# A change to a kernel

A Trainium2 kernel in raw Bass. Each change is traced through the code before it is run; then its result is given, and at the end why.

## The inputs

From the reference program:

~~~python
kernel_name = 'mk_vit_tower_cls_d1_tok_img768_r4_d9675c'
~~~

The reference program's inputs, by name, type and shape:

~~~text
x: float32 [128, 3, 64, 64]
cls_tok: float32 [1, 1, 192]
L0_tok_proj_weight: float32 [192, 3, 32, 32]
L0_tok_proj_bias: float32 [192]
L0_tok_pinv: float32 [256, 1024]
L0_attn_w_qkv: float32 [192, 576]
L0_attn_b_qkv: float32 [576]
L0_attn_w_out: float32 [192, 192]
L0_attn_b_out: float32 [192]
L0_ffn_in_weight: float32 [768, 192]
L0_ffn_in_bias: float32 [768]
L0_ffn_out_weight: float32 [768, 192]
~~~

## The kernel

This version passes the check below. Parts that the changes do not touch are left out, as marked.

~~~python
from contextlib import ExitStack
import concourse.bass as bass
from concourse import mybir
F32 = mybir.dt.float32
F32R = mybir.dt.float32r
ALU = mybir.AluOpType
ACT = mybir.ActivationFunctionType
AX = mybir.AxisListType
P = 128
E = 192
EH = E // 2
HEADS, DK = 12, 16
HH = HEADS // 2
B, C, PIX = 128, 3, 256
OLD = 1024
NP, NT = 16, 17
GB = 16
G = B // GB
GT = GB * NP
TILES = GT // P
CW = 2 * GB
QT = GB * NT
QW = QT + 32 - NT
SB = 8
STEPS = GB // SB
HK = HH * NT
HID = 768
HC = HID // P
XC = C * PIX // P
OC = OLD // P
EPS = 1e-5
SCALE = DK ** -0.5
WARM = 2
def vit_tower(nc, xt, wt, pinvt, pbias, cls, wqkv, bqkv, bv, wout, bout, win, bin_, w2, ident, hmask, v_dram, vcls_dram,
              out_p, out_c):
    with ExitStack() as ctx:
        def sb(name, shape, dt=F32):
            return ctx.enter_context(nc.sbuf_tensor(name, shape, dt))
        def pb(name):
            return ctx.enter_context(nc.psum_tensor(name, [P, 512], F32))
        def sem(name):
            return ctx.enter_context(nc.semaphore(name))
# ... lines 43 to 64 left out
        hb_s = sb("hb_s", [P, 4, TILES, E])
# ... lines 66 to 71 left out
        xn2 = sb("xn2", [P, TILES + 1, E])
        xs1 = sb("xs1", [P, TILES, 2, E], F32R)
        xs2 = sb("xs2", [P, TILES + 1, 2, E], F32R)
        xT1 = sb("xT1", [P, 3, GT + CW], F32R)
        xT2 = sb("xT2", [P, 3, GT + P], F32R)
# ... lines 77 to 89 left out
        cT = sb("cT", [EH, 2, 2, GT])
        cTc = sb("cTc", [EH, 2, B])
        h2 = sb("h2", [P, 2, TILES, E])
# ... lines 93 to 97 left out
        d_ps = [pb("d0"), pb("d1"), pb("d2"), pb("d3")]
        s_ps, a_ps = pb("s_ps"), pb("a_ps")
        v_ps = [pb("v0"), pb("v1")]
        fold_ps = [s_ps, a_ps, v_ps[0], v_ps[1]]
        def qkv_bank(p, f):
            return d_ps[(2, 3, 0 if p else 1)[f]]
        def half_bank(p, f, m):
            bank = (s_ps, a_ps)[f] if p == 0 and m == 1 else qkv_bank(p, f)
            return bank[:, 0:GT + CW] if p == 0 else bank[:, m * GT:(m + 1) * GT]
        def attn_bank(s):
            return v_ps[0] if s == 1 else a_ps
        def turn_bank(p, t):
            return d_ps[t + (2 if p else 0)]
        def ffn_bank(g, f):
            return d_ps[(3, 2 if g == G - 2 else 0, 1)[f]]
        w_in = [sem(f"w_in{k}") for k in range(OC)]
        x_in = [sem("x_in0"), sem("x_in1")]
        cls_in, small_in, wqkv_in, late_in, win_in = map(sem, ("cls_in", "small_in", "wqkv_in", "late_in", "win_in"))
        v_in = [sem("v_in0"), sem("v_in1")]
        v_stored, vcls_stored, vcls_in = map(sem, ("v_stored", "vcls_stored", "vcls_in"))
        out_done = [sem("out_done0"), sem("out_done1"), sem("out_done2")]
        pe_fold, pe_embed, pe_t1, pe_qk, pe_v, pe_s, pe_pt, pe_pv, pe_ct, pe_o, pe_t2, pe_f1, pe_f2 = map(sem, (
            "pe_fold", "pe_embed", "pe_t1", "pe_qk", "pe_v", "pe_s", "pe_pt", "pe_pv", "pe_ct", "pe_o", "pe_t2",
            "pe_f1", "pe_f2"))
        pe_cls_t = sem("pe_cls_t")
        act_x1, act_qk, act_exp, act_pt, act_ct, act_x2, act_g, act_hi1, act_hi2, act_w = map(sem, (
            "act_x1", "act_qk", "act_exp", "act_pt", "act_ct", "act_x2", "act_g", "act_hi1", "act_hi2", "act_w"))
        act_cls_x, act_cls_hi = map(sem, ("act_cls_x", "act_cls_hi"))
        dve_fold, dve_h, dve_xn, dve_lo, dve_k, dve_val, dve_sub, dve_cx, dve_h2, dve_xn2, dve_lo2, dve_out = map(sem, (
            "dve_fold", "dve_h", "dve_xn", "dve_lo", "dve_k", "dve_val", "dve_sub", "dve_cx", "dve_h2", "dve_xn2",
            "dve_lo2", "dve_out"))
        dve_ve, dve_chain, dve_cls_xn, dve_cls_lo, dve_cls_val, dve_init, dve_w = map(sem, (
            "dve_ve", "dve_chain", "dve_cls_xn", "dve_cls_lo", "dve_cls_val", "dve_init", "dve_w"))
        pool_rstd, pool_hb, pool_zero, pool_w = map(sem, ("pool_rstd", "pool_hb", "pool_zero", "pool_w"))
        ITER = range(-2, G + 1)
# ... lines 133 to 143 left out
        def _(sp):
            def load_x(g):
                if g >= 2:
                    sp.wait_ge(pe_embed, TILES * (g - 1))
                sp.dma_start(x_s[:, g % 2], xt[g]).then_inc(x_in[g % 2], 16)
# ... lines 149 to 162 left out
            def place_v(g):
                sp.wait_ge(dve_val, g + 1)
                sp.dma_start(v_dram[g].rearrange("(t p) e -> p t e", p=P), v_tok[:]).then_inc(v_stored, 16)
                if g >= 2:
                    sp.wait_ge(pe_pv, STEPS * (g - 1))
                sp.wait_ge(v_stored, 16 * (g + 1))
                for h in range(HH):
# ... lines 170 to 195 left out
        def _(pe):
            def mm(out, lhsT, rhs, start, stop):
                return pe.matmul(out, lhsT, rhs, start=start, stop=stop)
            def split_product(out, hi, lo, cols, xT, n):
                mm(out, hi[:, 0, cols], xT[:, 0, 0:n], True, False)
                mm(out, lo[:, 0, cols], xT[:, 0, 0:n], False, False)
                mm(out, lo[0:E - P, 1, cols], xT[0:E - P, 1, 0:n], False, False)
                mm(out, hi[:, 1, cols], xT[:, 1, 0:n], False, False)
                return mm(out, hi[:, 2, cols], xT[:, 2, 0:n], False, True)
            def fold(k):
                pe.wait_ge(w_in[k], 32 if k % 2 == 0 else 16)
                for ph in range(2):
                    for n in range(2):
                        last = mm(fold_ps[2 * ph + n][:, 0:288], pinv_s[:, k, ph * P:(ph + 1) * P],
                                  wt_s[:, k, n * 288:(n + 1) * 288], k == 0, k == OC - 1)
                        if k == OC - 1:
                            last.then_inc(pe_fold, 1)
            def embed(g, t, bank):
                if t == 0:
                    pe.wait_ge(x_in[g % 2], 16 * (g // 2 + 1))
                for c in range(XC):
                    last = mm(bank[:, 0:E], x_s[:, g % 2, c, t * P:(t + 1) * P], wf[:, c % 2, c // 2, :],
                              c == 0, c == XC - 1)
                last.then_inc(pe_embed, 1)
            def turn(bank, xs, t):
                src = xs[:, t].rearrange("p a e -> p (a e)")
                for c in range(3):
                    last = pe.transpose(bank[:, c * P:(c + 1) * P].bitcast(F32R), src[:, c * P:(c + 1) * P], id_r[:, :])
                return last
            def project_v(bank, t, at):
                cols, tok = slice(2 * E, 3 * E), slice(t * P, (t + 1) * P if t < TILES else GT + CW)
                out = bank[0:tok.stop - tok.start, at:at + E]
                x0, x1, x2 = (xT1[:, c, tok] for c in range(3))
                mm(out, x0, wqkv_hi[:, 0, cols], True, False)
                mm(out, x0, wqkv_lo[:, 0, cols], False, False)
                mm(out, xT1[0:E - P, 1, tok], wqkv_lo[0:E - P, 1, cols], False, False)
                mm(out, x1, wqkv_hi[:, 1, cols], False, False)
                return mm(out, x2, wqkv_hi[:, 2, cols], False, True)
            def project(g, f):
                n = GT + (CW if g == 0 else 0)
                for m in range(2):
                    last = split_product(half_bank(g, f, m)[0:EH, :], wqkv_hi, wqkv_lo,
                                         slice(f * E + m * EH, f * E + (m + 1) * EH), xT1, n)
                return last
            def scores(s):
                g = s // STEPS
                pe.wait_ge(dve_k, g + 1)
                pe.wait_ge(act_qk, 2 * g + 2)
                if s >= 1:
                    pe.wait_ge(dve_sub, s)
                for tl in range(2):
                    for j in range(4):
                        b = (s % STEPS) * SB + tl * 4 + j
                        for hf in range(2):
                            last = mm(s_ps[32 * j:32 * j + 32, tl * 204 + hf * HK:tl * 204 + (hf + 1) * HK],
                                      qT[:, g % 2, hf, b * NT:b * NT + 32], kbd[:, g % 2, hf, b, :], True, True)
                last.then_inc(pe_s, 1)
            def p_transposes(s):
                pe.wait_ge(act_exp, s + 1)
                if s >= 2:
                    pe.wait_ge(act_ct, s)
                for tl in range(2):
                    for hf in range(2):
                        last = pe.transpose(attn_bank(s)[0:HK, (tl * 2 + hf) * P:(tl * 2 + hf + 1) * P],
                                            pexp[:, tl, hf * HK:(hf + 1) * HK], id_s[:, :])
                last.then_inc(pe_pt, 1)
            def pv(s):
                g = s // STEPS
                pe.wait_ge(act_pt, s + 1)
                if s % STEPS == 0:
                    pe.wait_ge(v_in[g % 2], 16 * 2 * HH * (g // 2 + 1))
                if s == 0:
                    pe.wait_ge(vcls_in, 16 * HH)
                for tl in range(2):
                    for hf in range(2):
                        for j in range(4):
                            last = mm(attn_bank(s)[32 * j:32 * j + 32, tl * E + hf * EH:tl * E + (hf + 1) * EH],
                                      pT[:, s % 2, tl, hf, 32 * j:32 * j + 32],
                                      vbd[:, g % 2, (s % STEPS) * SB + tl * 4 + j, hf, :], True, True)
                last.then_inc(pe_pv, 1)
            def c_transposes(s):
                pe.wait_ge(dve_cx, s + 1)
                for tl in range(2):
                    for hf in range(2):
                        last = pe.transpose(attn_bank(s)[0:EH, (hf * 2 + tl) * P:(hf * 2 + tl + 1) * P],
                                            cx[:, tl, hf * EH:(hf + 1) * EH], id_s[:, :])
                last.then_inc(pe_ct, 1)
            def out_proj(bank, lhs, t):
                for kc in range(2):
                    last = mm(bank[:, 0:E], lhs[:, kc, t * P:(t + 1) * P], wout_s[:, kc, :], kc == 0, kc == 1)
                last.then_inc(pe_o, 1)
            def ffn1(bank, f):
                for m in range(2):
                    last = split_product(bank[:, m * GT:(m + 1) * GT], win_hi, win_lo,
                                         slice((2 * f + m) * P, (2 * f + m + 1) * P), xT2, GT)
                last.then_inc(pe_f1, 1)
            def ffn2(bank, t):
                for c in range(HC):
                    last = mm(bank[:, 0:E], gl[:, c, t * P:(t + 1) * P], w2_s[:, c, :], c == 0, c == HC - 1)
                last.then_inc(pe_f2, 1)
# ... lines 296 to 300 left out
            pe.wait_ge(dve_cls_lo, 1)
            turn(d_ps[0], xs1, 0).then_inc(pe_cls_t, 1)
            fold(4)
            fold(5)
            pe.wait_ge(act_cls_x, 1)
            pe.wait_ge(dve_w, 1)
            project_v(d_ps[2], TILES, 0).then_inc(pe_v, 1)
            fold(6)
            fold(7)
            pe.wait_ge(dve_fold, 4)
            def project_group(p, f):
                pe.wait_ge(act_x1, p + 1)
                if f < 2 and p == 0:
                    pe.wait_ge(dve_h, 2 * TILES)
                if f < 2:
                    project(p, f).then_inc(pe_qk, 1)
                else:
                    for t in range(TILES):
                        last = project_v(qkv_bank(p, f), t, t * E)
                    last.then_inc(pe_v, 1)
            def embed_group(a, t):
                if t == 0 and a >= 3:
                    pe.wait_ge(dve_h2, TILES * (a - 2))
                if a == 0:
                    pe.wait_ge(dve_cls_val, 1)
                if a == 2 and t == 1:
                    pe.wait_ge(dve_val, 1)
                embed(a, t, d_ps[t + (2 if a == 1 else 0)])
            def turn_group(p):
                pe.wait_ge(dve_lo, p + 1)
                if p == 0:
                    pe.wait_ge(dve_h, TILES)
                if p >= 3:
                    pe.wait_ge(dve_out, TILES * (p - 2))
                turn(turn_bank(p, 0), xs1, 0)
                turn(turn_bank(p, 1), xs1, 1).then_inc(pe_t1, 1)
            def second_ffn(e, t):
                if t == 0:
                    pe.wait_ge(act_g, 3 * e + 3)
                ffn2(d_ps[2 + t], t)
            for a in range(2):
                for t in range(TILES):
                    embed_group(a, t)
            turn_group(0)
            for f in (2, 1, 0):
                project_group(0, f)
            for i in range(G):
                prj, emb, fin = i + 1 < G, i + 2 < G, i >= 1
                p, a, d = i + 1, i + 2, i - 1
                s0, s1 = STEPS * i, STEPS * i + 1
                if i == 0:
                    embed_group(a, 0)
                scores(s0)
                if i == 0:
                    embed_group(a, 1)
                if i >= 2:
                    second_ffn(i - 2, 0)
                    if i < G - 1:
                        second_ffn(i - 2, 1)
                if fin:
                    if d == 0:
                        pe.wait_ge(late_in, 16 * 3)
                    pe.wait_ge(act_ct, STEPS * (d + 1))
                    pe.wait_ge(act_g, 3 * d)
                    out_proj(d_ps[0], cT[:, d % 2], 0)
                    out_proj(d_ps[1], cT[:, d % 2], 1)
                if prj:
                    turn_group(p)
                p_transposes(s0)
                if i == G - 1:
                    second_ffn(i - 2, 1)
                if emb and i >= 1:
                    embed_group(a, 0)
                if i == 0:
                    project_group(p, 1)
                    scores(s1)
                    pe.wait_ge(dve_h, TILES * a + 1)
                    project_group(p, 2)
                    p_transposes(s1)
                    project_group(p, 0)
                if i == G - 2:
                    project_group(p, 1)
                pv(s0)
                if i >= 1:
                    scores(s1)
                if emb and i >= 1:
                    embed_group(a, 1)
                if fin:
                    pe.wait_ge(dve_lo2, d + 1)
                    turn(v_ps[0], xs2, 0)
                    turn(v_ps[1], xs2, 1).then_inc(pe_t2, 1)
                c_transposes(s0)
                if emb and i >= 1:
                    project_group(p, 1)
                    pe.wait_ge(dve_h, TILES * a + 1)
                if prj and i >= 1:
                    project_group(p, 2)
                if i >= 1:
                    p_transposes(s1)
                if prj and i >= 1:
                    project_group(p, 0)
                if i == G - 1:
                    pe.wait_ge(act_ct, s0 + 1)
                    out_proj(d_ps[0], cT[:, i % 2], 0)
                    pe.wait_ge(dve_out, TILES * d)
                if fin and not emb:
                    pe.wait_ge(act_x2, d + 1)
                    if prj:
                        pe.wait_ge(act_qk, 2 * p + 1)
                    ffn1(d_ps[3], 0)
                pv(s1)
                if fin and emb:
                    pe.wait_ge(act_x2, d + 1)
                    if d == 0:
                        pe.wait_ge(pool_w, 1)
                    pe.wait_ge(act_qk, 2 * p + 1)
                    ffn1(d_ps[3], 0)
                if fin:
                    if prj:
                        pe.wait_ge(dve_val, p + 1)
                    if not emb:
                        ffn1(ffn_bank(d, 1), 1)
                c_transposes(s1)
                if fin:
                    if emb:
                        ffn1(ffn_bank(d, 1), 1)
                        pe.wait_ge(dve_h, TILES * a + 2)
                    ffn1(d_ps[1], 2)
                if i == G - 1:
                    pe.wait_ge(dve_lo2, G)
                    turn(d_ps[0], xs2, 2).then_inc(pe_t2, 1)
            def early_ffn(bank, chunks):
                for n, c in enumerate(chunks):
                    last = split_product(bank[:, n * P:(n + 1) * P], win_hi, win_lo, slice(c * P, (c + 1) * P),
                                         xT2[:, :, GT:GT + P], P)
                last.then_inc(pe_f1, 1)
            pe.wait_ge(act_ct, STEPS * G)
            out_proj(s_ps, cT[:, (G - 1) % 2], 1)
            out_proj(a_ps, cTc, 0)
            second_ffn(G - 2, 0)
            pe.wait_ge(act_x2, G)
            early_ffn(v_ps[0], range(4))
            early_ffn(v_ps[1], range(4, HC))
            pe.wait_ge(dve_lo2, G + 1)
            turn(d_ps[0], xs2, 0)
            turn(s_ps, xs2, 1).then_inc(pe_t2, 1)
            second_ffn(G - 2, 1)
            pe.wait_ge(act_g, 3 * (G - 1) + 2)
            ffn2(d_ps[1], 2)
            pe.wait_ge(act_x2, G + 1)
            pe.wait_ge(dve_out, TILES * (G - 1))
            for f in range(3):
                ffn1((d_ps[2], d_ps[3], a_ps)[f], f)
            for f in range(3):
                pe.wait_ge(act_g, 3 * (G - 1) + 2 + f + 1)
                for c in (2 * f, 2 * f + 1):
                    for t in range(2):
# ... lines 458 to 461 left out
        def _(act):
            act.dma_start(hcls[:], cls.partition_broadcast(P)).then_inc(cls_in, 16)
            act.dma_start(wqkv_raw[:], wqkv).then_inc(wqkv_in, 16)
            for dst, src in ((id_s[:], ident), (mask_s[:], hmask), (bqkv_s[:], bqkv),
                             (pbias_s[:], pbias.partition_broadcast(P)), (bout_s[:], bout.partition_broadcast(P)),
                             (bv_s[:], bv.partition_broadcast(P))):
                act.dma_start(dst, src).then_inc(small_in, 16)
            def exp(s):
                act.wait_ge(dve_sub, s + 1)
                if s >= 1:
                    act.wait_ge(pe_pt, s)
                act.activation(pexp[:], ssub[:], ACT.Exp, scale=SCALE).then_inc(act_exp, 1)
            def p_out(s):
                act.wait_ge(pe_pt, s + 1)
                act.activation(pT[:, s % 2].rearrange("p a b q -> p (a b q)"), attn_bank(s)[0:HK, :], ACT.Copy).then_inc(act_pt, 1)
            def c_out(s):
                g = s // STEPS
                act.wait_ge(pe_ct, s + 1)
                if s % STEPS == 0 and g >= 2:
                    act.wait_ge(pe_o, TILES * (g - 1))
                src = attn_bank(s)[0:EH, :].rearrange("p (h b q) -> p h b q", h=2, q=32)
                dst = cT[:, g % 2, :, (s % STEPS) * P:(s % STEPS + 1) * P].rearrange("p h (b q) -> p h b q", q=NP)
                act.activation(dst, src[:, :, :, 0:NP], ACT.Copy)
                act.activation(cTc[:, :, s * SB:(s + 1) * SB], src[:, :, :, NP], ACT.Copy).then_inc(act_ct, 1)
            def with_bias(f, m, src, dst):
                return act.activation(dst, src, ACT.Identity, bias=bqkv_s[:, 2 * f + m:2 * f + m + 1])
            def images(f, r, m):
                return (qT[:, r, m, 0:QT], kT[:, m, :])[f].rearrange("p (b t) -> p b t", t=NT)
            def qk_out(g, f):
                act.wait_ge(pe_qk, 2 * g + (1 if f == 1 else 2))
                if f == 0 and g >= 2:
                    act.wait_ge(pe_s, STEPS * (g - 1))
                if f == 1 and g >= 1:
                    act.wait_ge(dve_k, g)
                for m in range(2):
                    bank = half_bank(g, f, m)[0:EH, :]
                    last = with_bias(f, m, bank[:, 0:GT].rearrange("p (b t) -> p b t", t=NP),
                                     images(f, g % 2, m)[:, :, 0:NP])
                    if g == 0:
                        for r in range(2 if f == 0 else 1):
                            last = with_bias(f, m, bank[:, GT:GT + GB], images(f, r, m)[:, :, NP])
                last.then_inc(act_qk, 1)
            def turn_out(bank, xT, t):
                return act.activation(xT[:, :, t * P:(t + 1) * P],
                                      bank[:, 0:3 * P].rearrange("p (c t) -> p c t", c=3), ACT.Copy)
            def high(xs, xn, n, at=0):
                return act.activation(xs[:, at:at + n, 0, :], xn[:, at:at + n, :], ACT.Copy)
            def gelu(g, f):
                act.wait_ge(pe_f1, 3 * g + f + 1)
                if f == 0 and g >= 1:
                    act.wait_ge(pe_f2, TILES * g)
                for m in range(2):
                    last = act.activation(gl[:, 2 * f + m, 0:GT], ffn_bank(g, f)[:, m * GT:(m + 1) * GT],
                                          ACT.Gelu, bias=bin_s[:, 2 * f + m:2 * f + m + 1])
                last.then_inc(act_g, 1)
            act.wait_ge(small_in, 16 * 6)
            act.activation(id_r[:], id_s[:], ACT.Copy)
            act.wait_ge(dve_cls_xn, 1)
            high(xs1, xn1, 1).then_inc(act_cls_hi, 1)
            act.wait_ge(wqkv_in, 16)
            act.activation(wqkv_hi[:], wqkv_raw[:], ACT.Copy).then_inc(act_w, 1)
# ... lines 523 to 525 left out
            act.wait_ge(dve_init, 2)
            def turned_1(p):
                act.wait_ge(pe_t1, p + 1)
                if p >= 1:
                    act.wait_ge(pe_qk, 2 * p)
                    act.wait_ge(pe_v, p + 1)
                for t in range(TILES):
                    last = turn_out(turn_bank(p, t), xT1, t)
                last.then_inc(act_x1, 1)
            def high_1(a):
                act.wait_ge(dve_xn, a + 1)
                if a >= 1:
                    act.wait_ge(pe_t1, a)
                high(xs1, xn1, TILES).then_inc(act_hi1, 1)
            high_1(0)
            turned_1(0)
            high_1(1)
            qk_out(0, 1)
            qk_out(0, 0)
            for i in range(G):
                prj, emb, fin = i + 1 < G, i + 2 < G, i >= 1
                p, a, d = i + 1, i + 2, i - 1
                s0, s1 = STEPS * i, STEPS * i + 1
                exp(s0)
                if prj:
                    turned_1(p)
                p_out(s0)
                if i == 0:
                    qk_out(p, 1)
                    high_1(a)
                if i == 1:
                    act.wait_ge(win_in, 16)
                    act.activation(win_hi[:], win_raw, ACT.Copy).then_inc(act_w, 1)
                if fin:
                    act.wait_ge(dve_xn2, d + 1)
                    if d >= 1:
                        act.wait_ge(pe_t2, d)
                    high(xs2, xn2, TILES).then_inc(act_hi2, 1)
                if i == G - 2:
                    qk_out(p, 1)
                exp(s1)
                if i == 0:
                    p_out(s1)
                    qk_out(p, 0)
                if fin:
                    act.wait_ge(pe_t2, d + 1)
                    if d >= 1:
                        act.wait_ge(pe_f1, 3 * d)
                    turn_out(v_ps[0], xT2, 0)
                    turn_out(v_ps[1], xT2, 1).then_inc(act_x2, 1)
                c_out(s0)
                if emb and i >= 1:
                    qk_out(p, 1)
                if i >= 1:
                    p_out(s1)
                if emb and i >= 1:
                    high_1(a)
                if prj and i >= 1:
                    qk_out(p, 0)
                if i == G - 1:
                    act.wait_ge(dve_xn2, G)
                    high(xs2, xn2, 1, at=2).then_inc(act_hi2, 1)
                if i == 0:
                    c_out(s1)
                if fin:
                    if d == 0:
                        act.wait_ge(late_in, 16 * 3)
                    gelu(d, 0)
                    if not emb:
                        gelu(d, 1)
                    c_out(s1)
                    if emb:
                        gelu(d, 1)
                    gelu(d, 2)
            act.wait_ge(pe_t2, G)
            turn_out(d_ps[0], xT2, 2).then_inc(act_x2, 1)
            act.wait_ge(dve_xn2, G + 1)
            act.wait_ge(pe_t2, G - 1)
            high(xs2, xn2, 2).then_inc(act_hi2, 1)
            for bank, part in ((v_ps[0], range(4)), (v_ps[1], range(4, HC))):
                act.wait_ge(pe_f1, 3 * (G - 1) + (1 if part[0] == 0 else 2))
                for n, c in enumerate(part):
                    last = act.activation(gl[:, c, GT:GT + P], bank[:, n * P:(n + 1) * P], ACT.Gelu,
                                          bias=bin_s[:, c:c + 1])
                last.then_inc(act_g, 1)
            act.wait_ge(pe_t2, G + 1)
            act.wait_ge(pe_f1, 3 * (G - 1))
            turn_out(d_ps[0], xT2, 0)
            turn_out(s_ps, xT2, 1).then_inc(act_x2, 1)
            act.wait_ge(pe_f2, TILES * (G - 1))
            for f in range(3):
                act.wait_ge(pe_f1, 3 * (G - 1) + 2 + f + 1)
                for m in range(2):
                    last = act.activation(gl[:, 2 * f + m, 0:GT], (d_ps[2], d_ps[3], a_ps)[f][:, m * GT:(m + 1) * GT],
                                          ACT.Gelu, bias=bin_s[:, 2 * f + m:2 * f + m + 1])
                last.then_inc(act_g, 1)
        @block.vector
        def _(dve):
            linked = [0]
            def link(ins):
                linked[0] += 1
                ins.then_inc(dve_chain, 1)
                dve.wait_ge(dve_chain, linked[0])
            def stats(src, ln, n, at=0):
                for t in range(at, at + n):
                    link(dve.bn_stats(st[:, ln, t, :], src(t)))
                for t in range(at, at + n):
                    ins = dve.bn_aggr(mv[:, ln, t, :], st[:, ln, t, :])
                link(ins)
                dve.tensor_scalar(ve[:, ln, at:at + n], mv[:, ln, at:at + n, 1], EPS, None,
                                  ALU.add).then_inc(dve_ve, 1)
            def normalise(src, dst, ln, n, what, at=0):
                dve.wait_ge(pool_rstd, nth[what])
                for t in range(at, at + n):
                    ins = dve.tensor_scalar(dst[:, t, :], src(t), mv[:, ln, t, 0:1], rstd[:, ln, t:t + 1],
                                            ALU.subtract, ALU.mult)
                return ins
            def low(xs, xn, n, at=0):
                return dve.tensor_tensor(xs[:, at:at + n, 1, :], xn[:, at:at + n, :],
                                         xs[:, at:at + n, 0, :].bitcast(F32), ALU.subtract)
            def softmax_top(s):
                dve.wait_ge(pe_s, s + 1)
                sc = s_ps[:, 0:2 * HEADS * NT].rearrange("p (h k) -> p h k", k=NT)
                link(dve.tensor_reduce(smax[:], sc, AX.X, ALU.max))
                if s >= 1:
                    dve.wait_ge(act_exp, s)
                dve.tensor_tensor(ssub[:].rearrange("p a (h k) -> p (a h) k", k=NT), sc,
                                  smax[:].unsqueeze(2).to_broadcast([P, 2 * HEADS, NT]),
                                  ALU.subtract).then_inc(dve_sub, 1)
            def softmax_sum(s):
                dve.wait_ge(act_exp, s + 1)
                link(dve.tensor_reduce(ssum[:], pexp[:].rearrange("p a (h k) -> p (a h) k", k=NT), AX.X, ALU.add))
                dve.reciprocal(rinv[:], ssum[:]).then_inc(dve_chain, 1)
                linked[0] += 1
                return linked[0]
            def context(s, summed):
                dve.wait_ge(pe_pv, s + 1)
                dve.wait_ge(dve_chain, summed)
                if s >= 1:
                    dve.wait_ge(pe_ct, s)
                dve.tensor_tensor(cx[:].rearrange("p a (h d) -> p (a h) d", d=DK),
                                  attn_bank(s)[:, 0:2 * E].rearrange("p (h d) -> p h d", d=DK),
                                  rinv[:].unsqueeze(2).to_broadcast([P, 2 * HEADS, DK]),
                                  ALU.mult).then_inc(dve_cx, 1)
            def masks(g):
                dve.wait_ge(act_qk, 2 * g + 1)
                if g >= 2:
                    dve.wait_ge(pe_s, STEPS * (g - 1))
                for h in range(HH):
                    ins = dve.tensor_scalar(
                        kbd[:, g % 2, :, :, h * NT:(h + 1) * NT].rearrange("p a b t -> p (a b) t"),
                        kT[:].rearrange("p a (b t) -> p (a b) t", t=NT), mask_s[:, h:h + 1], None, ALU.mult)
                ins.then_inc(dve_k, 1)
            def values(g):
                dve.wait_ge(pe_v, g + 2)
                if g >= 1:
                    dve.wait_ge(v_stored, 16 * g)
                dve.tensor_tensor(v_tok[:], qkv_bank(g, 2)[:, 0:TILES * E].rearrange("p (t e) -> p t e", e=E),
                                  bv_s[:].unsqueeze(1).to_broadcast([P, TILES, E]), ALU.add).then_inc(dve_val, 1)
            dve.memset(cT[:, 0].rearrange("p h t -> p (h t)"), 0.0).then_inc(dve_init, 1)
            dve.memset(mhalf[:], -0.5)
            for r in range(2):
# ... lines 688 to 691 left out
            stats(lambda t: hcls[:], 0, 1)
            normalise(lambda t: hcls[:], xn1, 0, 1, ("cls", 0)).then_inc(dve_cls_xn, 1)
            dve.wait_ge(act_cls_hi, 1)
            low(xs1, xn1, 1).then_inc(dve_cls_lo, 1)
            dve.wait_ge(act_w, 1)
            dve.tensor_tensor(wqkv_lo[:], wqkv_raw[:, 0:2], wqkv_hi[:, 0:2].bitcast(F32),
                              ALU.subtract).then_inc(dve_w, 1)
            dve.wait_ge(small_in, 16 * 6)
            dve.wait_ge(pe_v, 1)
            dve.tensor_tensor(vcls[:], d_ps[2][0:CW, 0:E], bv_s[0:CW, :], ALU.add).then_inc(dve_cls_val, 1)
            for n in range(4):
                dve.wait_ge(pe_fold, n + 1)
                dve.tensor_copy(wf[:, n // 2].rearrange("p c e -> p (c e)")[:, (n % 2) * 288:(n % 2 + 1) * 288],
                                fold_ps[n][:, 0:288]).then_inc(dve_fold, 1)
            def embedded(a, t):
                dve.wait_ge(pe_embed, TILES * a + t + 1)
                if a >= 1 and t == 0:
                    dve.wait_ge(pool_hb, a)
                dve.tensor_tensor(h_s[:, t, :], d_ps[t + (2 if a == 1 else 0)][:, 0:E], pbias_s[:],
                                  ALU.add).then_inc(dve_h, 1)
            def norm_stats_1(a):
                dve.wait_ge(dve_h, TILES * (a + 1))
                stats(lambda t: h_s[:, t, :], 0, TILES)
            def norm_1(a):
                if a >= 1:
                    dve.wait_ge(act_hi1, a)
                normalise(lambda t: h_s[:, t, :], xn1, 0, TILES, ("ln1", a)).then_inc(dve_xn, 1)
            def low_1(a):
                dve.wait_ge(dve_xn, a + 1)
                dve.wait_ge(act_hi1, a + 1)
                low(xs1, xn1, TILES).then_inc(dve_lo, 1)
            def finished(e, t):
                if e >= 2 and t == 0:
                    dve.wait_ge(out_done[e % 2], 16 * (e // 2))
                dve.wait_ge(pe_f2, TILES * e + t + 1)
                dve.tensor_tensor(os_[:, e % 2, t, :], d_ps[2 + t][:, 0:E], h2[:, e % 2, t, :],
                                  ALU.add).then_inc(dve_out, 1)
            for t in range(TILES):
                embedded(0, t)
# ... lines 731 to 734 left out
                embedded(1, t)
            norm_stats_1(1)
            norm_1(1)
            values(0)
            masks(0)
            low_1(1)
            for i in range(G):
                prj, emb, fin = i + 1 < G, i + 2 < G, i >= 1
                p, a, d = i + 1, i + 2, i - 1
                s0, s1 = STEPS * i, STEPS * i + 1
                if i == 0:
                    embedded(a, 0)
                softmax_top(s0)
                if i == 0:
                    embedded(a, 1)
                if i >= 2:
                    finished(i - 2, 0)
                summed = softmax_sum(s0)
                if 2 <= i < G - 1:
                    finished(i - 2, 1)
                if i == 0:
                    norm_stats_1(a)
                    norm_1(a)
                    softmax_top(s1)
                    masks(p)
                    values(p)
                if fin:
                    dve.wait_ge(pool_hb, d + 1)
                    for t in range(TILES):
                        dve.wait_ge(pe_o, TILES * d + t + 1)
                        dve.tensor_tensor(h2[:, d % 2, t, :], d_ps[t][:, 0:E], hb_s[:, d % 4, t, :],
                                          ALU.add).then_inc(dve_h2, 1)
                    dve.wait_ge(dve_h2, TILES * (d + 1))
                    stats(lambda t: h2[:, d % 2, t, :], 1, TILES)
                    if d >= 1:
                        dve.wait_ge(act_hi2, d)
                    normalise(lambda t: h2[:, d % 2, t, :], xn2, 1, TILES, ("ln2", d)).then_inc(dve_xn2, 1)
                    dve.wait_ge(dve_xn2, d + 1)
                if i == G - 1:
                    finished(i - 2, 1)
                if emb and i >= 1:
                    embedded(a, 0)
                context(s0, summed)
                if fin:
                    dve.wait_ge(act_hi2, d + 1)
                    low(xs2, xn2, TILES).then_inc(dve_lo2, 1)
                if i >= 1:
                    softmax_top(s1)
                if emb and i >= 1:
                    embedded(a, 1)
                    norm_stats_1(a)
                summed = softmax_sum(s1)
                if emb and i >= 1:
                    norm_1(a)
                if prj and i >= 1:
                    masks(p)
                if i == G - 1:
                    dve.wait_ge(pe_o, TILES * i + 1)
                    dve.wait_ge(pool_hb, i + 1)
                    link(dve.tensor_tensor(h2[:, i % 2, 0, :], d_ps[0][:, 0:E], hb_s[:, i % 4, 0, :], ALU.add))
                    stats(lambda t: h2[:, i % 2, 0, :], 1, 1, at=2)
                    normalise(lambda t: h2[:, i % 2, 0, :], xn2, 1, 1, ("early", 0), at=2).then_inc(dve_xn2, 1)
                    dve.wait_ge(dve_xn2, G)
                    dve.wait_ge(act_hi2, G)
                    low(xs2, xn2, 1, at=2).then_inc(dve_lo2, 1)
                context(s1, summed)
                if prj and i >= 1:
                    values(p)
                if emb:
                    low_1(a)
            d = G - 1
            last_h2 = [h2[:, d % 2, 1, :], h2c[:]]
            for t in range(2):
                dve.wait_ge(pe_o, TILES * d + t + 2)
                ins = dve.tensor_tensor(last_h2[t], (s_ps, a_ps)[t][:, 0:E], (hb_s[:, d % 4, 1, :], hbcls[:])[t],
                                        ALU.add)
            link(ins)
            stats(lambda t: last_h2[t], 1, 2)
            dve.wait_ge(act_hi2, G - 1)
            normalise(lambda t: last_h2[t], xn2, 1, 2, ("ln2", d)).then_inc(dve_xn2, 1)
            finished(G - 2, 0)
            dve.wait_ge(dve_xn2, G + 1)
            dve.wait_ge(act_hi2, G + 1)
            low(xs2, xn2, 2).then_inc(dve_lo2, 1)
            finished(G - 2, 1)
            dve.wait_ge(out_done[d % 2], 16 * (d // 2))
            dve.wait_ge(pe_f2, TILES * d + 1)
            dve.tensor_tensor(os_[:, d % 2, 0, :], d_ps[1][:, 0:E], h2[:, d % 2, 0, :], ALU.add).then_inc(dve_out, 1)
            for t in range(2):
                dve.wait_ge(pe_f2, TILES * d + t + 2)
                dve.tensor_tensor((os_[:, d % 2, 1, :], osc[:])[t], v_ps[t][:, 0:E], last_h2[t],
                                  ALU.add).then_inc(dve_out, 1)
        @block.gpsimd
        def _(pool):
            def inverse_root(ln, n, what, at=0):
                pool.wait_ge(dve_ve, nth[what])
                pool.tensor_tensor(rstd[:, ln, at:at + n], ve[:, ln, at:at + n], mhalf[:, 0:n],
                                   ALU.pow).then_inc(pool_rstd, 1)
# ... lines 833 to 838 left out
            for i in ITER:
# ... lines 840 to 842 left out
                if d == 0:
                    pool.wait_ge(act_w, 2)
                    pool.tensor_tensor(win_lo[:], win_raw[:, 0:2], win_hi[:, 0:2].bitcast(F32),
                                       ALU.subtract).then_inc(pool_w, 1)
                if i == G - 1:
                    inverse_root(1, 1, ("early", 0), at=2)
                if a < G:
                    inverse_root(0, TILES, ("ln1", a))
                    pool.tensor_tensor(hb_s[:, a % 4], h_s[:], bout_s[:].unsqueeze(1).to_broadcast([P, TILES, E]),
                                       ALU.add).then_inc(pool_hb, 1)
def kernel(x, cls_tok, L0_tok_proj_weight, L0_tok_proj_bias, L0_tok_pinv, L0_attn_w_qkv, L0_attn_b_qkv,
           L0_attn_w_out, L0_attn_b_out, L0_ffn_in_weight, L0_ffn_in_bias, L0_ffn_out_weight):
# ... lines 855 to 857 left out
    def lay(a):
        return np.ascontiguousarray(a)
    def chunks(w):
        return np.concatenate([w, w], axis=0).reshape(3, P, -1).transpose(1, 0, 2)
# ... lines 862 to 880 left out
    args = [nc.dram_tensor(n, a.shape, F32, kind="ExternalInput").ap() for n, a in arrays.items()]
    v_dram = nc.dram_tensor("v_dram", [G, GT, E], F32, kind="Internal").ap()
    vcls_dram = nc.dram_tensor("vcls_dram", [CW, E], F32, kind="Internal").ap()
    out_p = nc.dram_tensor("out_p", [G, P, TILES, E], F32, kind="ExternalOutput").ap()
    out_c = nc.dram_tensor("out_c", [B, E], F32, kind="ExternalOutput").ap()
# ... lines 886 to 890 left out
~~~

## The check

Each version is built for the chip and then run in the instruction-level simulator with its race detector on. The run must end, and the outputs must be finite and agree with the reference within bounds. A version can fail by a data race, a semaphore race, a deadlock, NaN or inf, wrong values, a read of memory that it has not written, or a refusal by the build. The simulator fills memory that was never written with NaN and refuses most reads of bytes that still belong to an earlier tile. The race detector takes semaphore waits and drains, with what follows from them, as order. Queue order serves between TensorE's matmuls and transposes, except in the row-tile case below; on another engine it does not order a compute instruction's write after an earlier compute instruction's read, whatever the distance. It also counts as data races, when nothing orders them, two engines on one PSUM bank and 32-partition quadrant, reads included; two matmuls from different row tiles of one tiling mode into one bank and quadrant; and two Pool instructions in which different Q7 cores both read or both write the same 16 partitions, the cores being counted from each operand's start partition. A wait on an engine's compute instruction covers its earlier compute instructions. Most reads of SBUF or PSUM bytes last written under another tensor's name are refused, padding included.

## Change 1, to the kernel above

~~~diff
--- before.py
+++ after.py
@@ -107,8 +107,10 @@
         def attn_bank(s):
             return v_ps[0] if s == 1 else a_ps
         def turn_bank(p, t):
-            return d_ps[t + (2 if p else 0)]
+            return (v_ps[t] if p >= 2 else d_ps[t + 2 * p])
         def ffn_bank(g, f):
+            if g == G - 3 and f == 2:
+                return v_ps[1]
             return d_ps[(3, 2 if g == G - 2 else 0, 1)[f]]
         w_in = [sem(f"w_in{k}") for k in range(OC)]
         x_in = [sem("x_in0"), sem("x_in1")]
@@ -330,8 +332,10 @@
                 pe.wait_ge(dve_lo, p + 1)
                 if p == 0:
                     pe.wait_ge(dve_h, TILES)
+                if p == 1:
+                    pe.wait_ge(act_qk, 2)
                 if p >= 3:
-                    pe.wait_ge(dve_out, TILES * (p - 2))
+                    pe.wait_ge(act_x2, p - 2)
                 turn(turn_bank(p, 0), xs1, 0)
                 turn(turn_bank(p, 1), xs1, 1).then_inc(pe_t1, 1)
             def second_ffn(e, t):
@@ -350,82 +354,90 @@
                 s0, s1 = STEPS * i, STEPS * i + 1
                 if i == 0:
                     embed_group(a, 0)
+                    embed_group(a, 1)
+                    turn_group(p)
                 scores(s0)
                 if i == 0:
-                    embed_group(a, 1)
-                if i >= 2:
+                    project_group(p, 1)
+                    pe.wait_ge(dve_h, TILES * a + 1)
+                    project_group(p, 2)
+                    p_transposes(s0)
+                    scores(s1)
+                    project_group(p, 0)
+                    pv(s0)
+                    p_transposes(s1)
+                    c_transposes(s0)
+                    pv(s1)
+                    continue
+                if i == 1:
+                    c_transposes(s0 - 1)
+                if prj and i >= 2:
+                    turn_group(p)
+                if 2 <= i < G - 1:
                     second_ffn(i - 2, 0)
-                    if i < G - 1:
-                        second_ffn(i - 2, 1)
-                if fin:
-                    if d == 0:
-                        pe.wait_ge(late_in, 16 * 3)
-                    pe.wait_ge(act_ct, STEPS * (d + 1))
-                    pe.wait_ge(act_g, 3 * d)
-                    out_proj(d_ps[0], cT[:, d % 2], 0)
-                    out_proj(d_ps[1], cT[:, d % 2], 1)
-                if prj:
+                    second_ffn(i - 2, 1)
+                if i == G - 1:
+                    ffn1(ffn_bank(i - 2, 2), 2)
+                if d == 0:
+                    pe.wait_ge(late_in, 16 * 3)
+                pe.wait_ge(act_ct, STEPS * (d + 1))
+                pe.wait_ge(act_g, 3 * d - (1 if i == G - 1 else 0))
+                out_proj(d_ps[0], cT[:, d % 2], 0)
+                out_proj(d_ps[1], cT[:, d % 2], 1)
+                if i == 1:
                     turn_group(p)
                 p_transposes(s0)
-                if i == G - 1:
-                    second_ffn(i - 2, 1)
-                if emb and i >= 1:
+                if emb:
                     embed_group(a, 0)
-                if i == 0:
-                    project_group(p, 1)
-                    scores(s1)
-                    pe.wait_ge(dve_h, TILES * a + 1)
-                    project_group(p, 2)
-                    p_transposes(s1)
-                    project_group(p, 0)
-                if i == G - 2:
+                elif prj:
                     project_group(p, 1)
                 pv(s0)
-                if i >= 1:
-                    scores(s1)
-                if emb and i >= 1:
+                scores(s1)
+                if emb:
                     embed_group(a, 1)
-                if fin:
+                elif prj:
+                    project_group(p, 2)
+                else:
+                    second_ffn(i - 2, 0)
+                if emb:
                     pe.wait_ge(dve_lo2, d + 1)
                     turn(v_ps[0], xs2, 0)
                     turn(v_ps[1], xs2, 1).then_inc(pe_t2, 1)
                 c_transposes(s0)
-                if emb and i >= 1:
+                if not emb:
+                    pe.wait_ge(dve_lo2, d + 1)
+                    turn(v_ps[0], xs2, 0)
+                    turn(v_ps[1], xs2, 1).then_inc(pe_t2, 1)
+                if emb:
                     project_group(p, 1)
                     pe.wait_ge(dve_h, TILES * a + 1)
-                if prj and i >= 1:
                     project_group(p, 2)
-                if i >= 1:
-                    p_transposes(s1)
-                if prj and i >= 1:
+                p_transposes(s1)
+                if prj:
                     project_group(p, 0)
-                if i == G - 1:
+                else:
+                    second_ffn(i - 2, 1)
                     pe.wait_ge(act_ct, s0 + 1)
                     out_proj(d_ps[0], cT[:, i % 2], 0)
+                pv(s1)
+                pe.wait_ge(act_x2, d + 1)
+                if d == 0:
+                    pe.wait_ge(pool_w, 1)
+                if prj:
+                    pe.wait_ge(act_qk, 2 * p + 1)
+                else:
                     pe.wait_ge(dve_out, TILES * d)
-                if fin and not emb:
-                    pe.wait_ge(act_x2, d + 1)
-                    if prj:
-                        pe.wait_ge(act_qk, 2 * p + 1)
-                    ffn1(d_ps[3], 0)
-                pv(s1)
-                if fin and emb:
-                    pe.wait_ge(act_x2, d + 1)
-                    if d == 0:
-                        pe.wait_ge(pool_w, 1)
-                    pe.wait_ge(act_qk, 2 * p + 1)
-                    ffn1(d_ps[3], 0)
-                if fin:
-                    if prj:
-                        pe.wait_ge(dve_val, p + 1)
-                    if not emb:
-                        ffn1(ffn_bank(d, 1), 1)
+                ffn1(d_ps[3], 0)
+                if prj:
+                    pe.wait_ge(dve_val, p + 1)
+                if not emb:
+                    ffn1(ffn_bank(d, 1), 1)
                 c_transposes(s1)
-                if fin:
-                    if emb:
-                        ffn1(ffn_bank(d, 1), 1)
-                        pe.wait_ge(dve_h, TILES * a + 2)
-                    ffn1(d_ps[1], 2)
+                if emb:
+                    ffn1(ffn_bank(d, 1), 1)
+                    pe.wait_ge(dve_h, TILES * a + 2)
+                if i != G - 2:
+                    ffn1(ffn_bank(d, 2), 2)
                 if i == G - 1:
                     pe.wait_ge(dve_lo2, G)
                     turn(d_ps[0], xs2, 2).then_inc(pe_t2, 1)
@@ -546,56 +558,62 @@
                 prj, emb, fin = i + 1 < G, i + 2 < G, i >= 1
                 p, a, d = i + 1, i + 2, i - 1
                 s0, s1 = STEPS * i, STEPS * i + 1
+                if i >= 2 and prj:
+                    turned_1(p)
                 exp(s0)
-                if prj:
+                if i == 1:
                     turned_1(p)
+                if i == 0:
+                    turned_1(p)
+                    qk_out(p, 1)
+                    p_out(s0)
+                    exp(s1)
+                    high_1(a)
+                    qk_out(p, 0)
+                    p_out(s1)
+                    c_out(s0)
+                    c_out(s1)
+                    continue
                 p_out(s0)
-                if i == 0:
-                    qk_out(p, 1)
-                    high_1(a)
+                if i == G - 1:
+                    gelu(i - 2, 2)
                 if i == 1:
                     act.wait_ge(win_in, 16)
                     act.activation(win_hi[:], win_raw, ACT.Copy).then_inc(act_w, 1)
-                if fin:
-                    act.wait_ge(dve_xn2, d + 1)
-                    if d >= 1:
-                        act.wait_ge(pe_t2, d)
-                    high(xs2, xn2, TILES).then_inc(act_hi2, 1)
+                act.wait_ge(dve_xn2, d + 1)
+                if d >= 1:
+                    act.wait_ge(pe_t2, d)
+                high(xs2, xn2, TILES).then_inc(act_hi2, 1)
                 if i == G - 2:
                     qk_out(p, 1)
                 exp(s1)
-                if i == 0:
-                    p_out(s1)
+                if not emb:
+                    c_out(s0)
+                act.wait_ge(pe_t2, d + 1)
+                if d >= 1:
+                    act.wait_ge(pe_f1, 3 * d)
+                turn_out(v_ps[0], xT2, 0)
+                turn_out(v_ps[1], xT2, 1).then_inc(act_x2, 1)
+                if emb:
+                    c_out(s0)
+                    qk_out(p, 1)
+                p_out(s1)
+                if emb:
+                    high_1(a)
+                if prj:
                     qk_out(p, 0)
-                if fin:
-                    act.wait_ge(pe_t2, d + 1)
-                    if d >= 1:
-                        act.wait_ge(pe_f1, 3 * d)
-                    turn_out(v_ps[0], xT2, 0)
-                    turn_out(v_ps[1], xT2, 1).then_inc(act_x2, 1)
-                c_out(s0)
-                if emb and i >= 1:
-                    qk_out(p, 1)
-                if i >= 1:
-                    p_out(s1)
-                if emb and i >= 1:
-                    high_1(a)
-                if prj and i >= 1:
-                    qk_out(p, 0)
+                if d == 0:
+                    act.wait_ge(late_in, 16 * 3)
+                gelu(d, 0)
+                if not emb:
+                    gelu(d, 1)
+                c_out(s1)
+                if emb:
+                    gelu(d, 1)
                 if i == G - 1:
                     act.wait_ge(dve_xn2, G)
                     high(xs2, xn2, 1, at=2).then_inc(act_hi2, 1)
-                if i == 0:
-                    c_out(s1)
-                if fin:
-                    if d == 0:
-                        act.wait_ge(late_in, 16 * 3)
-                    gelu(d, 0)
-                    if not emb:
-                        gelu(d, 1)
-                    c_out(s1)
-                    if emb:
-                        gelu(d, 1)
+                if i != G - 2:
                     gelu(d, 2)
             act.wait_ge(pe_t2, G)
             turn_out(d_ps[0], xT2, 2).then_inc(act_x2, 1)
@@ -744,63 +762,71 @@
                 s0, s1 = STEPS * i, STEPS * i + 1
                 if i == 0:
                     embedded(a, 0)
-                softmax_top(s0)
-                if i == 0:
                     embedded(a, 1)
-                if i >= 2:
-                    finished(i - 2, 0)
-                summed = softmax_sum(s0)
-                if 2 <= i < G - 1:
-                    finished(i - 2, 1)
-                if i == 0:
+                    softmax_top(s0)
                     norm_stats_1(a)
                     norm_1(a)
+                    summed = softmax_sum(s0)
                     softmax_top(s1)
                     masks(p)
                     values(p)
-                if fin:
-                    dve.wait_ge(pool_hb, d + 1)
-                    for t in range(TILES):
-                        dve.wait_ge(pe_o, TILES * d + t + 1)
-                        dve.tensor_tensor(h2[:, d % 2, t, :], d_ps[t][:, 0:E], hb_s[:, d % 4, t, :],
-                                          ALU.add).then_inc(dve_h2, 1)
-                    dve.wait_ge(dve_h2, TILES * (d + 1))
-                    stats(lambda t: h2[:, d % 2, t, :], 1, TILES)
-                    if d >= 1:
-                        dve.wait_ge(act_hi2, d)
-                    normalise(lambda t: h2[:, d % 2, t, :], xn2, 1, TILES, ("ln2", d)).then_inc(dve_xn2, 1)
-                    dve.wait_ge(dve_xn2, d + 1)
+                    context(s0, summed)
+                    summed = softmax_sum(s1)
+                    low_1(a)
+                    context(s1, summed)
+                    continue
+                softmax_top(s0)
+                if 2 <= i < G - 1:
+                    finished(i - 2, 0)
+                if i >= 2:
+                    summed = softmax_sum(s0)
+                if 2 <= i < G - 1:
+                    finished(i - 2, 1)
+                dve.wait_ge(pool_hb, d + 1)
+                for t in range(TILES):
+                    dve.wait_ge(pe_o, TILES * d + t + 1)
+                    dve.tensor_tensor(h2[:, d % 2, t, :], d_ps[t][:, 0:E], hb_s[:, d % 4, t, :],
+                                      ALU.add).then_inc(dve_h2, 1)
+                dve.wait_ge(dve_h2, TILES * (d + 1))
+                stats(lambda t: h2[:, d % 2, t, :], 1, TILES)
+                if i == 1:
+                    summed = softmax_sum(s0)
+                if d >= 1:
+                    dve.wait_ge(act_hi2, d)
+                normalise(lambda t: h2[:, d % 2, t, :], xn2, 1, TILES, ("ln2", d)).then_inc(dve_xn2, 1)
+                dve.wait_ge(dve_xn2, d + 1)
+                if emb:
+                    embedded(a, 0)
+                context(s0, summed)
+                dve.wait_ge(act_hi2, d + 1)
+                low(xs2, xn2, TILES).then_inc(dve_lo2, 1)
+                softmax_top(s1)
+                if emb:
+                    embedded(a, 1)
+                    norm_stats_1(a)
+                if i == G - 2:
+                    values(p)
+                if i == G - 1:
+                    finished(i - 2, 0)
+                summed = softmax_sum(s1)
+                if emb:
+                    norm_1(a)
+                if prj:
+                    masks(p)
                 if i == G - 1:
                     finished(i - 2, 1)
-                if emb and i >= 1:
-                    embedded(a, 0)
-                context(s0, summed)
-                if fin:
-                    dve.wait_ge(act_hi2, d + 1)
-                    low(xs2, xn2, TILES).then_inc(dve_lo2, 1)
-                if i >= 1:
-                    softmax_top(s1)
-                if emb and i >= 1:
-                    embedded(a, 1)
-                    norm_stats_1(a)
-                summed = softmax_sum(s1)
-                if emb and i >= 1:
-                    norm_1(a)
-                if prj and i >= 1:
-                    masks(p)
-                if i == G - 1:
                     dve.wait_ge(pe_o, TILES * i + 1)
                     dve.wait_ge(pool_hb, i + 1)
                     link(dve.tensor_tensor(h2[:, i % 2, 0, :], d_ps[0][:, 0:E], hb_s[:, i % 4, 0, :], ALU.add))
                     stats(lambda t: h2[:, i % 2, 0, :], 1, 1, at=2)
+                context(s1, summed)
+                if i == G - 1:
                     normalise(lambda t: h2[:, i % 2, 0, :], xn2, 1, 1, ("early", 0), at=2).then_inc(dve_xn2, 1)
                     dve.wait_ge(dve_xn2, G)
                     dve.wait_ge(act_hi2, G)
                     low(xs2, xn2, 1, at=2).then_inc(dve_lo2, 1)
-                context(s1, summed)
-                if prj and i >= 1:
+                if emb:
                     values(p)
-                if emb:
                     low_1(a)
             d = G - 1
             last_h2 = [h2[:, d % 2, 1, :], h2c[:]]
~~~

### Trace

1. The diff in order, with G=8, TILES=2, STEPS=2.
 - `turn_bank`: groups p>=2 transpose into v0/v1, p=1 stays in d2/d3. `ffn_bank(5,2)` becomes v1.
 - `turn_group`: p=1 waits `act_qk` 2; for p>=3 `dve_out` 2(p-2) is replaced by `act_x2` p-2.
 - PE loop: trip 0 is rewritten and ends in `continue`; c_transposes(1) moves to trip 1; turn_group goes after scores for i>=2; trip 6 runs project_group(7,1) after p_transposes(12) and project_group(7,2) after scores(13); the second FFN of group 5 and ffn1(5,2) move within trip 7.
 - ACT loop: trip 0 rewritten, turned_1 moved, gelu(5,2) moved to trip 7, c_out(s0) reordered when `emb` is false.
 - DVE loop: trip 0 rewritten, softmax_sum moved at i=1, values(7) moved earlier, finished(5,*) moved later, early normalise after context.

2. Trip 0 on PE. embed(2,0) writes d0, last read by turned_1(0), which `act_x1` 1 covered. embed(2,1) writes d1 after `dve_val` 1. turn_group(1) writes d2/d3, which qk_out(0,0) and qk_out(0,1) read; the new `pe.wait_ge(act_qk, 2)` orders that. project(1,1) waits `act_x1` 2. project(1,2) into d0 follows `dve_h` 5, embedded(2,0). These accesses are ordered.

3. Does trip 0 hang? ACT runs exp(0), turned_1(1), qk_out(1,1), p_out(0), exp(1). exp(0) needs dve_sub 1, which needs scores(0). exp(1) needs dve_sub 2 from softmax_top(1), after softmax_sum(0), so pexp is not overwritten early. masks(1) needs act_qk 3, which ACT reaches before exp(1). c_out(1) needs pe_ct 2, from c_transposes(1) in trip 1, behind scores(2), whose waits are dve_k 2, act_qk 4 and dve_sub 2, all reachable. No cycle there.

4. Stat counts. DVE's `stats` order remains ln1(2), then ln2(d), ln1(a) per trip, then ln2(6), early. The definition of `nth` is left out, but the printed order of `dve_ve` increments is the same before and after, and the pool loop is untouched.

5. Trip 1, v0 and v1. turn_group(2) writes v0, last read by c_out(1); `act_ct` 2 is waited before out_proj. turn(v_ps[0], xs2) then waits `dve_lo2` 1, which needs `act_hi2` 1, which ACT posts after turned_1(2). v0/v1 are handed over in order. out_proj(d0) follows `act_ct` 2, which needs dve_cx 2 after values(1). Trip 1's d0 is also ordered.

6. Trip 2, a middle trip. turn_group(3) waits `act_x2` 1: the xs2 evacuation of v0/v1 is finished. second_ffn(0,0) and (0,1) write d2 and d3 after `act_g` 3. Question: who protects d3 from project_group(3,1) while `finished(0,1)` still reads it, now that `dve_out` has left turn_group? PE first runs embed_group(4,0), which waits `dve_h2` 4. On DVE those increments come after finished(0,1), and a wait on an engine's compute instruction covers its earlier compute instructions. PE also waits `dve_lo2` 2 and `dve_cx` 5 before project_group(3,1). The removed wait is replaced in trips 2 to 5.

7. Trip 6: i=6, p=7, d=5, s0=12, `emb` false, `prj` true. The PE order is:
 - scores(12), waiting dve_k 7, act_qk 14, dve_sub 12;
 - turn_group(7), waiting dve_lo 8, act_x2 5;
 - second_ffn(4,0) into d2 and second_ffn(4,1) into d3, waiting act_g 15;
 - out_proj into d0 and d1, waiting act_ct 12, act_g 15;
 - p_transposes(12), waiting act_exp 13, act_ct 12;
 - `elif prj: project_group(p, 1)`, waiting act_x1 8, into qkv_bank(7,1) = d3.
 The embed of step 6, with its `dve_h2` wait, is absent here.

8. The reader of d3 is `finished(4, 1)`: `dve.wait_ge(pe_f2, TILES * e + t + 1)`, that is pe_f2 10, then a tensor_tensor on `d_ps[2 + t][:, 0:E]` = d3. On DVE it stands after softmax_top(12), finished(4,0) and softmax_sum(12). Does any PE wait between second_ffn(4,1) and project_group(7,1) follow it?
 - act_exp 13 comes from exp(12), which waits dve_sub 13, posted by softmax_top(12), before finished(4,1).
 - act_x1 8 comes from turned_1(7), which ACT now runs before exp(12), waiting pe_t1 8, pe_qk 14, pe_v 8.
 - act_ct 12 and act_g 15 belong to trip 5's work.
 None follows finished(4,1). Before the change, `pe.wait_ge(dve_out, 10)` in turn_group(7) stood after both second_ffn(4,*) and was exactly this order. In the new code no line replaces it in this trip. TensorE writes d3, partitions 0 to 95, columns 0 to 511, while VectorE may still be reading columns 0 to 191 of all 128 partitions.

9. A second place in the same trip: out_proj(d_ps[0]) of d=5 is read by DVE's h2 add, which posts dve_h2 11. project_group(7,2) writes qkv_bank(7,2) = d0. In between PE runs pv(12) (act_pt 13, v_in) and scores(13) (dve_sub 13). act_pt 13 is p_out(12), ahead of the `high` that waits dve_xn2 6; dve_sub 13 precedes the add. v_in[0] comes from SP: place_v(6), partly left out, starts from dve_val 7 of trip 5, and the printed lines give no tie to the add. Before the change this projection came behind `dve_lo2` and c_transposes(12) with `dve_cx` 13. The add and the projection are therefore unordered on d0, by the printed lines.

10. Does hardware or queue order help? The Trainium skill's PSUM page says TensorE writing and VectorE reading one bank and quadrant at once raise a collision, and no arbitration occurs. Queue order on PE says nothing about DVE. DVE's finished(4,1) also sits behind softmax_sum(12), which waits act_exp 13, the same event that releases p_transposes(12), so the overlap in time is quite possible too.

11. Remaining places, briefly. ffn1(5,2) into v1 in trip 7 is meant to follow turn xs2(5), and gelu(5,2) reads it after p_out(14); out_proj's `act_g` 17 is 3*6-1, matching gelu(5,1) and avoiding a wait on gelu(5,2). second_ffn(5,0) then waits act_g 18 from gelu(5,2), which ACT reaches before exp(15). The new xs2 turn into v1 follows dve_lo2 7, behind act_hi2 7 and so behind gelu(5,2). No deadlock appears here.

12. Weighing. Trips 0 to 5 are ordered by printed lines. Trip 6 lost the `dve_out` wait and has no embed to stand in: project_group(7,1) into d3 against finished(4,1) is unordered on every schedule and is met first; project_group(7,2) into d0 against the h2 add follows. Wrong values could come of the same overwrite, but the race detector should report it as a data race. The forecast is a data race on PSUM bank d3.

Verdict before the run: it fails with a data race (chance of passing: 4 in 100).

### Result

The version failed with a data race.

~~~text
PsumBankConflict: PSUM bank conflict (core 0): DVE READ(d3) and the earlier PE WRITE(d3) both use PSUM bank 3, partitions 0-31, and nothing orders them: the earlier instruction is PE instruction #1167 and engine DVE is only synchronized with PE instructions through #1152.
Prior Instruction I-1619 :  PE Matmult out=[dt.float32@d3_set+256:[[512, 96], [1, 256]]] in=[dt.float32r@xT1_set:[[864, 128], [1, 256]], dt.float32r@wqkv_lo_set+288:[[1152, 128], [1, 96]]] start_tensor_calc=False stop_tensor_calc=False tile_size=(128, 128) tile_position=(0, 0) 
Current Instruction I-3013 : DVE TensorTensor wait:S[pe_f2]>=10 out=[dt.float32@os_set+192:[[768, 128], [1, 192]]] in=[dt.float32@d3_set:[[512, 128], [1, 192]], dt.float32@h2_set+192:[[768, 128], [1, 192]]] op=AluOpType.add  update:S[dve_out]++1
~~~

## Trying a fix

Step 8 found it: the DVE read with `pe_f2` >= 10 is `finished(4, 1)`, and PE #1167, writing `d3` at offset 256 from `wqkv_lo`, is `project_group(7, 1)`. Step 9's `d0` overwrite is the same slip; each projection needs the wait for its bank's reader.

~~~diff
--- before.py
+++ after.py
@@ -391,4 +391,5 @@
                     embed_group(a, 0)
                 elif prj:
+                    pe.wait_ge(dve_out, TILES * (i - 1))
                     project_group(p, 1)
                 pv(s0)
@@ -397,4 +398,5 @@
                     embed_group(a, 1)
                 elif prj:
+                    pe.wait_ge(dve_h2, TILES * d + 1)
                     project_group(p, 2)
                 else:
~~~

In trip 6 `dve_out` 10 is posted by `finished(4, 1)` and `dve_h2` 11 by the `d0` add. Of PE's work, both readers need only what is issued before the waits, so no cycle arises; `values(7)` comes later on DVE. Trip 7's moved FFN banks are ordered by `act_x2`, `act_g` 17 and `dve_lo2` 7. The remaining risk is a fault in left-out SP or Pool lines, or one hidden by the first. Chance of passing: 88 in 100.

The patched version passed the check.

The run confirms that the two waits together clear the check; the patched version was not run on a chip. `dve_out` 10 cures the reported fault: `project_group(7, 1)` now starts behind `finished(4, 1)`. No run tested the `dve_h2` 11 hunk alone, so its need rests on the code. In trip 6 each added wait holds its projection, and the PE work queued behind it, until that DVE read is done; the rest of the change stays.

## Why change 1 failed

The deciding rule is in the Trainium skill's PSUM page: two engines on one bank and quadrant need order, and queue order on PE gives none against DVE. Before the change, `pe.wait_ge(dve_out, TILES * (p - 2))` in `turn_group(7)`, value 10, protected d3. A chip can be harmed too: by that page colliding reads mostly return wrong data, and the m=0 half overwrites columns that `finished(4, 1)` needs.

The trace in hindsight. Step 8 decided it: it lists the waits between `second_ffn(4, 1)` and `project_group(7, 1)` and finds none behind `finished(4, 1)`. One line of step 1 is false: `ffn1(5, 2)` does not move within trip 7. The kernel before the change ran it as `ffn1(d_ps[1], 2)` at the end of trip 6, where d=5, and the change carries it into trip 7. Step 11 places it in trip 7, and the verdict does not rest on this.

Step 9's second fault, `project_group(7, 2)` into d0 against the h2 add, is named by no message, so it stays likely. It rested partly on the left-out `place_v` lines. The patched version waits `dve_h2` for 11, which is the increment of the d0 add. Step 4 left the definition of `nth` unseen. The patched version's pass supports steps 3 and 11 on deadlock only in the simulator, with the added waits.

To carry over. When a wait that frees a PSUM bank is dropped because later waits imply it, check the trips where those later instructions are absent: here the second-to-last trip has no embed, so its projection reached d3 before the earlier read was ordered.
